# A change to a kernel

A Trainium2 kernel in Tile. Each change is traced through the code before it is run; then its result is given, and at the end why.

## The inputs

From the reference program:

~~~python
kernel_name = 'mk_gnn_resnorm_d1_gnn_160_9e9229'
def setup_inputs(seed: int = 0):
    np.random.seed(seed)
    _w = jnp.asarray
    def _rec_inputs():
        import jax
        import jax.numpy as jnp
        _gk = jax.random.key(seed)
        x = -1.686e-05 + 1 * jax.random.normal(jax.random.fold_in(_gk, 1), (50000, 160), jnp.float32)
        _s = jax.random.randint(jax.random.fold_in(_gk, 2), (800000,), 0, 50000, jnp.int32)
        _d = jax.random.randint(jax.random.fold_in(_gk, 3), (800000,), 0, 50000, jnp.int32)
        _loop = jnp.arange(50000, dtype=jnp.int32)
        src = jnp.concatenate([_s, _d, _loop])
        dst = jnp.concatenate([_d, _s, _loop])
        _o = jnp.argsort(dst, stable=True)
        src = src[_o]
        dst = dst[_o]
        edge_attr_4 = (-0.000107899 + 1.00008 * jax.random.normal(jax.random.fold_in(_gk, 11), (1650000, 4), jnp.float32))
        return x, src, dst, edge_attr_4
    x, src, dst, edge_attr_4 = _rec_inputs()
    def _L0_gnn_setup():
        import jax, jax.numpy as jnp
        import numpy as np
        N, E = (50000, 800000)
        MUL0, MUL1 = (64, 32)
        D = MUL0 + 3 * MUL1
        INV3 = float(1.0 / np.sqrt(3.0))
        INV6 = float(1.0 / np.sqrt(6.0))
        C0 = float(1.0 / np.sqrt(MUL0 + MUL1))
        C1 = float(np.sqrt(3.0 / (MUL0 + 2 * MUL1)))
        LIN_S = float(1.0 / np.sqrt(MUL0))
        LIN_V = float(1.0 / np.sqrt(MUL1))
        key = jax.random.key(seed)
        ks = jax.random.split(key, 10)
        x = jax.random.normal(ks[0], (N, D), dtype=jnp.float32)
        sh = jax.random.normal(ks[1], (E, 4), dtype=jnp.float32)
        edge_index = jax.random.randint(ks[2], (2, E), 0, N, dtype=jnp.int64)
        W1 = jax.random.normal(ks[3], (MUL0, MUL0), dtype=jnp.float32)
        W2 = jax.random.normal(ks[4], (MUL1, MUL0), dtype=jnp.float32)
        W3 = jax.random.normal(ks[5], (MUL0, MUL1), dtype=jnp.float32)
        W4 = jax.random.normal(ks[6], (MUL1, MUL1), dtype=jnp.float32)
        W5 = jax.random.normal(ks[7], (MUL1, MUL1), dtype=jnp.float32)
        Ws = jax.random.normal(ks[8], (MUL0, MUL0), dtype=jnp.float32)
        Wv = jax.random.normal(ks[9], (MUL1, MUL1), dtype=jnp.float32)
        return {'x': x, 'sh': sh, 'W1': W1, 'W2': W2, 'W3': W3, 'W4': W4, 'W5': W5, 'Ws': Ws, 'Wv': Wv, 'edge_index': edge_index}
    _L0_gnn_all = _L0_gnn_setup()
    _L0_gnn_in = {k: v for k, v in _L0_gnn_all.items() if k in ('W1', 'W2', 'W3', 'W4', 'W5', 'Ws', 'Wv', )}
    del _L0_gnn_all
    return {
        "x": x,
        "src": src,
        "dst": dst,
        "edge_attr_4": edge_attr_4,
        "L0_gnn_W1": _L0_gnn_in["W1"],
        "L0_gnn_W2": _L0_gnn_in["W2"],
        "L0_gnn_W3": _L0_gnn_in["W3"],
        "L0_gnn_W4": _L0_gnn_in["W4"],
        "L0_gnn_W5": _L0_gnn_in["W5"],
        "L0_gnn_Ws": _L0_gnn_in["Ws"],
        "L0_gnn_Wv": _L0_gnn_in["Wv"],
    }
~~~

## The kernel

This version passes the check below. Parts that the changes do not touch are left out, as marked.

~~~python
import math
from collections import deque
from contextlib import ExitStack
from functools import partial
import concourse.bass as bass
import concourse.tile as tile
from concourse import mybir
from concourse._compat import with_exitstack
from concourse.bass import ds
from concourse.masks import make_identity
F32 = mybir.dt.float32
I32 = mybir.dt.int32
BF16 = mybir.dt.bfloat16
U8 = mybir.dt.uint8
AF = mybir.ActivationFunctionType
ALU = mybir.AluOpType
AX = mybir.AxisListType
ET = mybir.EngineType
PSUM = bass.MemoryType.PSUM
LANDED = mybir.DependencyInfo(mybir.DependencyClass.Sync, mybir.DependencyReason.DATA)
P = 128
MUL0, MUL1 = 64, 32
D = MUL0 + 3 * MUL1
NK = 4
EPS = 1e-5
HALF = 0.5
# ... lines 27 to 30 left out
LIN_S = 1.0 / math.sqrt(MUL0)
LIN_V = 1.0 / math.sqrt(MUL1)
W = 32
QG = P // W
FB = P // NK
ND = D // FB
PG = 2
SG = 20
HEAD = 100
BP = 2
SB = 4
RP = 128
RS = 16
KM = 31
REST = 70
# ... lines 46 to 49 left out
    nb = n_nodes // nblk
    again = 9
    per_unit = P * n_nodes / n_edges
    group = max(g for g in range(1, 17)
                if g == 1 or (g + 0.2) * per_unit + 1 + 5 * math.sqrt(g * per_unit * per_unit / P) <= W)
# ... lines 55 to 59 left out
    rows = math.ceil((n_edges - eh) / row) + 2
# ... lines 61 to 65 left out
def tile_gnn_resnorm(ctx: ExitStack, tc: tile.TileContext, x, src, dst, attr, W1, W2, W3, W4, W5, Ws, Wv, out, n_edges):
    nc = tc.nc
    N = x.shape[0]
    NBLK, NB, GA, G, NU, NG, L, NH, NR, FAR = plan(N, n_edges)
    EH = NH * G * P
    degree = n_edges / N
    const = ctx.enter_context(tc.tile_pool(name="const", bufs=1))
    dram = ctx.enter_context(tc.tile_pool(name="dram", bufs=1, space=bass.MemoryType.DRAM))
    ident = const.tile([P, P], F32, name="ident")
    make_identity(nc, ident)
    eps_t = const.tile([P, 1], F32, name="eps_t")
    nc.gpsimd.memset(eps_t, EPS * HALF * HALF)
    slots = const.tile([P, P], F32, name="slots")
    nc.gpsimd.iota(slots, pattern=[[1, P]], base=0, channel_multiplier=0, allow_small_or_imprecise_dtypes=True)
    BWh = const.tile([D // 2, 2, NK, D], F32, name="BWh")
    BWk = const.tile([P, ND, D], F32, name="BWk")
    more = const.tile([1, 2], I32, name="more")
    src1 = src.rearrange("(e o) -> e o", o=1)
    xbytes = x.bitcast(U8).rearrange("n f -> (n f)")
    dst1 = dst.rearrange("(e o) -> e o", o=1)
    def weights(wp, psum):
        BS = wp.tile([MUL0, NK, D], F32, name="BS")
        BV = wp.tile([MUL1, 3, NK, D], F32, name="BV")
# ... lines 89 to 91 left out
        for name, w in (("W1", W1), ("W2", W2), ("W3", W3), ("W4", W4), ("W5", W5), ("Ws", Ws), ("Wv", Wv)):
            wsb[name] = wp.tile(list(w.shape), F32, name=name)
            nc.scalar.dma_start(wsb[name], w)
        def product(a, b):
            ra, ca = wsb[a].shape
            cb = wsb[b].shape[1]
            pt = psum.tile([ca, ra], F32, name="pt", tag="misc")
            nc.tensor.transpose(pt, wsb[a], ident[:ra, :ra])
            at = wp.tile([ca, ra], F32, name=f"{a}T")
            nc.vector.tensor_copy(at, pt)
            pp = psum.tile([ra, cb], F32, name="pp", tag="misc")
            nc.tensor.matmul(pp, at, wsb[b], start=True, stop=True)
            return pp
        def vec(rows, i):
            return rows[:, MUL0:D].rearrange("p (w i) -> p w i", i=3)[:, :, i]
        pp = product("W1", "Ws")
        nc.vector.tensor_scalar_mul(BS[:, 0, 0:MUL0], pp, C0 * LIN_S)
# ... lines 109 to 121 left out
        BVd = dram.tile([D, NK * D], F32, name="BVd")
# ... lines 123 to 128 left out
    def norm1(pool, ph, xt, n):
        y = pool.tile([P, D], F32, name="y")
        nc.vector.scalar_tensor_tensor(y[:n], ph, 0.0, xt, op0=ALU.max, op1=ALU.add)
        st = pool.tile([P, 6], F32, name="st")
        nc.vector.bn_stats(st[:n], y[:n])
        mv = pool.tile([P, 2], F32, name="mv")
        nc.vector.bn_aggr(mv[:n], st[:n])
        return y, mv
    def norm2(pool, mv, n):
        rstd = pool.tile([P, 1], F32, name="rstd")
        nc.scalar.activation(rstd[:n], mv[:n, 1:2], AF.Sqrt, bias=eps_t[:n])
        return rstd
    def norm3(o, y, mv, rstd, n):
        nc.vector.reciprocal(rstd[:n], rstd[:n])
        nc.vector.tensor_scalar(o[:n], y[:n], mv[:n, 0:1], rstd[:n], op0=ALU.subtract, op1=ALU.mult)
        return o
    def near(g):
        p = g * G * P
        return p / degree if p <= EH else EH / degree + (p - EH) / (degree - 1)
    nblocks = math.ceil(N / P)
    S = SB * P
    cuts = sorted({0, NH, NG} | {round(i * NG / 10 / SG) * SG for i in range(10)})
    parts = list(zip(cuts, cuts[1:]))
    offs = []
    for g0, g1 in parts:
        t = min((near(g) / N for g in range(g0, g1 + 1)), key=lambda t: abs(t - 0.5))
        offs.append(math.ceil(5 * math.sqrt(n_edges * max(0, t * (1 - t))) / (degree - 1) + 10))
    NSC = math.ceil(NG / SG)
    part_of = [next(i for i, (g0, g1) in enumerate(parts) if g0 <= s * SG < g1) for s in range(NSC)]
    off_of = [offs[i] for i in part_of]
    low = [max(math.floor(near(g)) - off_of[g // SG] - 1, 0) for g in range(NG)]
    low = [min(low[g:g + 2 * SG]) for g in range(NG)]
    high = [min(math.ceil(near(g)) + off_of[g // SG] + 1, N - 1) for g in range(NG)]
    seg_of = [n // S for n in low]
    NSEG = seg_of[-1] + 1
    assert seg_of == sorted(seg_of) and set(seg_of) == set(range(NSEG)) and NSEG * S >= nblocks * P
    TW = max(h - k * S for h, k in zip(high, seg_of)) + W
    first_of = [seg_of.index(k) for k in range(NSEG)]
    last_of = [max(g for g in range(NG) if low[g] < (b + 1) * P) for b in range(nblocks)]
    with tc.tile_pool(name="once", bufs=1) as once, tc.tile_pool(name="raw", bufs=2) as rawp, \
            tc.tile_pool(name="idx", bufs=2) as idxp, tc.tile_pool(name="rows", bufs=4) as rowp, \
            tc.tile_pool(name="ops", bufs=3) as op, tc.tile_pool(name="sums", bufs=3) as sump, \
            tc.tile_pool(name="ring", bufs=2) as ringp, tc.tile_pool(name="node", bufs=3) as np_, \
            tc.tile_pool(name="ahead", bufs=4) as aheadp, tc.tile_pool(name="outs", bufs=3) as outp, \
            tc.tile_pool(name="psC", bufs=1, space=PSUM) as psC, tc.tile_pool(name="psK", bufs=2, space=PSUM) as psK, \
            tc.tile_pool(name="psP", bufs=1, space=PSUM) as psP, tc.tile_pool(name="psA", bufs=3, space=PSUM) as psA, \
            tc.tile_pool(name="psM", bufs=1, space=PSUM) as psM, ExitStack() as later_pools:
        spotp, ownp = (later_pools.enter_context(tc.tile_pool(name=name, bufs=bufs))
                       for name, bufs in (("spot", 3), ("own", 2)))
        extremes = once.tile([P, 2, NSC], F32, name="extremes")
        count_ = once.tile([1, SG], F32, name="count")
        nc.gpsimd.iota(count_, pattern=[[1, SG]], base=0, channel_multiplier=0, allow_small_or_imprecise_dtypes=True)
        dev = once.tile([1, SG], F32, name="dev")
        nc.vector.memset(dev, 0.0)
        bank = psC.tile([P, 4, P], F32, name="bank")
        slotsP = bank[:, 0, :]
        nc.vector.tensor_copy(slotsP, slots)
        shareP, sumP = bank[:, 3, 64:64 + NK], bank[:, 3, 96:96 + BP * P // W]
        dq, loads = nc.sync, nc.scalar
        begun = []
        def load(s):
            q = loads if s else dq
            g0 = s * SG
            n = (min(NG, g0 + SG) - g0) * G
            if g0 >= NH:
                p0 = g0 * G * P - EH
                r6 = rawp.tile([P, P, 2 + NK], F32, name="r6")
                q.dma_start(r6[:n].rearrange("u p c -> u (p c)"),
                             edges[0, p0 * (2 + NK):(p0 + n * P) * (2 + NK)].rearrange("(u q) -> u q", u=n))
                return s, n, None, r6[:n, :, 0], r6[:n, :, 1], r6[:n, :, 2:]
            e = slice(g0 * G * P, (g0 * G + n) * P)
            ri = rawp.tile([P, 2, P], I32, name="ri")
            ra = rawp.tile([P, P, NK], F32, name="ra")
            q.dma_start(ri[:n, 0, :], src1[e].rearrange("(u p) o -> u (p o)", p=P))
            q.dma_start(ri[:n, 1, :], dst1[e].rearrange("(u p) o -> u (p o)", p=P))
            q.dma_start(ra[:n].rearrange("u p k -> u (p k)"), attr[e].rearrange("(u p) k -> u (p k)", p=P))
            return s, n, ri, None, None, ra[:n]
        def cast(loaded):
            s, n, ri, sf, df, af = loaded
            if ri is not None:
                rf = rawp.tile([P, 2, P], F32, name="rf")
                begun.append(nc.scalar.copy(rf[:n], ri[:n]))
                sf, df = rf[:n, 0, :], rf[:n, 1, :]
            return s, n, sf, df, af
        spot_of, spots_of, ring = {}, {}, {}
        def aim(s, ng, baseB):
            gs, off = slice(s * SG, s * SG + ng), off_of[s]
            g0, g1 = parts[part_of[s]]
            each = near(g0 + 1) - near(g0)
            center = idxp.tile([1, SG], I32, name="center")
            nc.vector.tensor_scalar(center, count_, each, near(g0) + (gs.start - g0) * each, op0=ALU.mult, op1=ALU.add)
            to = idxp.tile([1, SG], F32, name="to")
            nc.vector.scalar_tensor_tensor(to[:, :ng], center[:, :ng], float(-off), baseB[0:1, :ng], op0=ALU.add, op1=ALU.max)
            nc.vector.scalar_tensor_tensor(to[:, :ng], center[:, :ng], float(off), to[:, :ng], op0=ALU.add, op1=ALU.min)
            off_ = idxp.tile([1, SG], F32, name="off_")
            nc.vector.tensor_tensor(off_[:, :ng], baseB[0:1, :ng], to[:, :ng], op=ALU.not_equal)
            nc.vector.tensor_tensor(dev[:, :ng], dev[:, :ng], off_[:, :ng], op=ALU.add)
            spot = spotp.tile([1, SG], I32, name="spot")
            for k in sorted(set(seg_of[gs])):
                u = [g - gs.start for g in range(gs.start, gs.stop) if seg_of[g] == k]
                r = slice(u[0], u[-1] + 1)
                nc.vector.tensor_scalar(spot[:, r], to[:, r], float(-k * S), 0.0, op0=ALU.add, op1=ALU.max)
            spots_of[s] = spot
        def find(g):
            if g not in spot_of:
                s, u = g // SG, g % SG
                n = min(SG // 2, NG - g)
                _, v = nc.values_load_multi_w_load_instructions(
                    spots_of[s][0:1, u:u + n], engines=[ET.DVE], min_val=0, max_val=TW - W,
                    skip_runtime_bounds_check_because="held within bounds")
                for i in range(n):
                    k = seg_of[g + i]
                    spot_of[g + i] = nc.s_assert_within(v[i], low[g + i] - k * S, high[g + i] - k * S,
                                                        skip_runtime_bounds_check_because="held within bounds")
            return spot_of.pop(g)
        def place(cast_):
            s, n, sf, df, af = cast_
            ng = n // G
            first = idxp.tile([P, SG], F32, name="first")
            nc.vector.tensor_scalar(first[:n], starts[:n], df[:, 0:1], None, op0=ALU.mult)
            yield 1
            nc.tensor.matmul(bank[:, 3, :ng], ones[:n], first[:n, :ng], start=True, stop=True)
            baseB = idxp.tile([P, SG], F32, name="baseB")
            nc.vector.tensor_scalar(baseB[:, :ng], bank[:, 3, :ng], float(N - 1), None, op0=ALU.min)
            aim(s, ng, baseB)
            yield 1
            pi = bank[:, 1:3, :]
            nc.tensor.transpose(pi[:, 0, :n], sf, ident[:n, :n])
            nc.tensor.transpose(pi[:, 1, :n], df, ident[:n, :n])
            yield 1.5
            pk = psK.tile([P, NK, P], F32, name="pk")
            for k in range(NK):
                begun.append(nc.tensor.transpose(pk[:, k, :n], af[:, :, k], ident[:n, :n]))
                yield 0.75
            si = idxp.tile([P, P], I32, name="si")
            nc.vector.tensor_scalar(si[:, :n], pi[:, 0, :n], 0.0, float(N - 1), op0=ALU.max, op1=ALU.min)
            rel = idxp.tile([P, P], F32, name="rel")
            nc.vector.scalar_tensor_tensor(
                rel[:, :n].rearrange("p (g j) -> p g j", j=G), pi[:, 1, :n].rearrange("p (g j) -> p g j", j=G),
                float(N - 1), baseB[:, :ng].unsqueeze(2).to_broadcast([P, ng, G]),
                op0=ALU.min, op1=ALU.subtract)
            nc.vector.tensor_reduce(extremes[:, 0, s:s + 1], rel[:, :n], axis=AX.X, op=ALU.min)
            begun.append(nc.vector.tensor_reduce(extremes[:, 1, s:s + 1], rel[:, :n], axis=AX.X, op=ALU.max))
            placed[s] = si, rel, pk
        def gather(placed, u, n):
            xg = rowp.tile([P, PG * G, D], F32, name="xg")
            for j in range(n):
                nc.gpsimd.indirect_dma_start(
                    out=xg[:, j, :], out_offset=None, in_=x,
                    in_offset=bass.IndirectOffsetOnAxis(ap=placed[0][:, u + j:u + j + 1], axis=0))
            return [xg[:, j, :] for j in range(n)]
        def spread(placed, u, n):
            si, rel, pk = placed
            hot = op.tile([P, PG * G, W], F32, name="hot")
            nc.vector.tensor_tensor(hot[:, :n], slotsP[:, 0:W].unsqueeze(1).to_broadcast([P, n, W]),
                                    rel[:, u:u + n].unsqueeze(2).to_broadcast([P, n, W]), op=ALU.is_equal)
            ha = op.tile([P, PG * G, NK, W], F32, name="ha")
            nc.vector.tensor_tensor(ha[:, :n], hot[:, :n].unsqueeze(2).to_broadcast([P, n, NK, W]),
                                    pk[:, :, u:u + n].rearrange("p k u -> p u k").unsqueeze(3)
                                    .to_broadcast([P, n, NK, W]), op=ALU.mult)
            return ha
        written = {"misc": [], "ps": []}
        def fresh(kind):
            written[kind].append([])
        def wrote(kind, ins):
            ws = written[kind]
            for old in ws[-4] if kind == "ps" and len(ws) > 3 else []:
                tc.declare_no_dep(ins.ins, old, reason="its reader has waited for it")
            ws[-1].append(ins.ins)
            return ins
        def group_sums(p, rows, ha):
            ps = psA.tile([P, PG, D], F32, name="ps")
            fresh("ps")
            for j, xr in enumerate(rows):
                mm = nc.tensor.matmul(ps[:, j // G, :], ha[:, j].rearrange("p k w -> p (k w)"), xr,
                                      start=j % G == 0, stop=j % G == G - 1)
                if j % G == 0:
                    wrote("ps", mm)
                else:
                    written["ps"][-1].append(mm.ins)
                yield ps
        def turn_sums(p, ps):
            s, g, ng = pairs[p]
            at = sump.tile([P, PG, ND, W], F32, name="sums")
            nc.vector.transpose(at[:, :ng], ps[:, :ng].rearrange("p g (b f) -> p g b f", f=FB))
            for i in range(ng):
                k = seg_of[g + i]
                if k and g + i == first_of[k]:
# ... lines 317 to 320 left out
                here = ring[k][:, :, ds(find(g + i), W)]
                nc.vector.tensor_tensor(here, here, at[:, i], op=ALU.add)
        halves = ((0, L // 2), (L // 2, L))
        C = 2 + NK
        npacks = math.ceil(NR / RP)
        real = math.ceil((n_edges - EH) / L)
        LW = math.ceil(L / W) * W
        def row_start(r):
            lo, hi = (math.floor(r * L * (1 - 1 / degree)) - 2 * FAR - 2, math.ceil(r * L * (1 - 1 / degree)) + 2 * FAR + 2)
            return (max(lo, 0), hi if r else 0), (max(math.floor((EH + r * L) / degree) - FAR - 2, 0),
                                                  math.ceil((EH + r * L) / degree) + FAR + 2)
        edges = dram.tile([1, (row_start(NR - 1)[0][1] + L) * C], F32, name="edges")
        selves = dram.tile([1, (row_start(NR - 1)[1][1] + W) * NK], F32, name="selves")
        edge_bytes = edges.bitcast(U8).rearrange("o f -> (o f)")
        self_bytes = selves.bitcast(U8).rearrange("o f -> (o f)")
        rows_stored = [0]
        def row_table(tmp):
            NT = npacks * RP
            raw = tmp.tile([1, NT], I32, name="raw")
            at = tmp.tile([1, NT], F32, name="at")
            node = tmp.tile([1, NT], F32, name="node")
            nc.vector.memset(raw[:, NR:], 0)
            with nc.allow_non_contiguous_dma(reason="one number of each row"):
                dq.dma_start(raw[:, :NR], dst[EH:EH + NR * L].rearrange("(o r e) -> o r e", o=1, e=L)[:, :, 0])
            nz = math.ceil((row_start(0)[1][1] + W) / P)
            zeros = tmp.tile([P, nz * NK], F32, name="zeros")
            nc.vector.memset(zeros, 0.0)
            dq.dma_start(selves[0, 0:P * nz * NK].rearrange("(p f) -> p f", p=P), zeros)
            nc.gpsimd.iota(at, pattern=[[L, NT]], base=0, channel_multiplier=0, allow_small_or_imprecise_dtypes=True)
            most, least = math.ceil(EH / degree) + FAR, max(math.floor(EH / degree) - FAR, 0)
            nc.vector.tensor_scalar(node, raw, float(N), float(-most), op0=ALU.min, op1=ALU.add)
            nc.vector.scalar_tensor_tensor(node, at, 1 / degree, node, op0=ALU.mult, op1=ALU.min)
            nc.vector.tensor_scalar(node, node, float(most - least), None, op0=ALU.add)
            nc.vector.scalar_tensor_tensor(node, at, 1 / degree, node, op0=ALU.mult, op1=ALU.max)
            nc.vector.tensor_scalar(node, node, float(least), None, op0=ALU.add)
            nc.vector.tensor_copy(spots[:, :NT], node)
            nc.vector.tensor_copy(node, spots[:, :NT])
            nc.vector.scalar_tensor_tensor(at, at, node[:, 0:1], node, op0=ALU.add, op1=ALU.subtract)
            moved = raw.bitcast(F32)
            nc.vector.scalar_tensor_tensor(moved[:, :NR], raw[:, :NR], float(N), node[:, :NR],
                                           op0=ALU.min, op1=ALU.subtract)
            nc.vector.tensor_reduce(strayed[0:1, 0:1], moved[:, :NR], axis=AX.X, op=ALU.min)
            nc.vector.tensor_reduce(strayed[0:1, 1:2], moved[:, :NR], axis=AX.X, op=ALU.max)
            by_round = spots.rearrange("o (c j t i) -> o c j t i", c=npacks, j=RS, t=2)
            for t, (what, width) in enumerate(((at, C), (node, NK))):
                nc.vector.tensor_scalar(by_round[:, :, :, t, :],
                                        what.rearrange("o (c i j) -> o c j i", c=npacks, j=RS), float(4 * width), None,
                                        op0=ALU.mult)
        def pack(c):
# ... lines 370 to 374 left out
            def read():
                T["pri"] = pri = packp.tile([P, 2, L + 1], I32, name="pri")
                T["pra"] = pra = packp.tile([P, LW, NK], F32, name="pra")
                loads.dma_start(pri[:n, 0, :L], src1[e].rearrange("(r e) o -> r (e o)", e=L))
                loads.dma_start(pri[:n, 1, :L], dst1[e].rearrange("(r e) o -> r (e o)", e=L))
                loads.dma_start(pri[:n, 1, L:], dst1[e0 + L:e0 + L + n * L].rearrange("(r e) o -> r (e o)", e=L)[:, 0:1])
                loads.dma_start(pra[:n, :L].rearrange("r e k -> r (e k)"), attr[e].rearrange("(r e) k -> r (e k)", e=L))
            def begin():
                T["prow"] = rows = packp.tile([P, L + 1, C], F32, name="prow")
# ... lines 384 to 386 left out
                T["marks"] = psP.tile([P, 512], F32, name="marks")
                T["cum"] = packp.tile([P, L + 1], F32, name="cum")
                T["hit"] = packp.tile([P, L], F32, name="hit")
                T["mine"] = packp.tile([P, W, NK], F32, name="mine")
# ... lines 391 to 395 left out
            def count(h, a, e):
                rows, m, cum, hit = T["prow"], T["marks"][:n], T["cum"], T["hit"][:, a:e]
                q = slice(0, e - a)
                nc.scalar.copy(m[:, q], T["pri"][:n, 0, a:e])
                nc.vector.tensor_tensor(hit[:n, q], m[:, q], rows[:n, a:e, 1], op=ALU.is_equal)
                nc.vector.tensor_tensor(m[:, q], m[:, q], rows[:n, a + 1:e + 1, 1], op=ALU.not_equal)
                nc.vector.tensor_tensor(m[:, q], m[:, q], hit[:n, q], op=ALU.mult)
                nc.vector.tensor_tensor_scan(cum[:n, a + 1:e + 1], m[:, q], limit[:n].to_broadcast([n, e - a]),
                                             cum[:n, a:a + 1], op0=ALU.add, op1=ALU.min)
            def mark(h, a, e):
                rows, m, cum, far = T["prow"], T["marks"][:n], T["cum"], T["far"]
                q = slice(0, e - a)
                nc.vector.scalar_tensor_tensor(m[:, q], cum[:n, a:e], float(KM), m[:, q], op0=ALU.is_lt, op1=ALU.mult)
                nc.vector.scalar_tensor_tensor(far[:n, a:e], m[:, q], 0.0, cum[:n, a + 1:e + 1],
                                               op0=ALU.is_equal, op1=ALU.mult)
                nc.vector.tensor_tensor(m[:, q], m[:, q], cum[:n, a + 1:e + 1], op=ALU.mult)
            def examine(h, a, e):
                rows, m, wk = T["prow"], T["marks"][:n], T["hit"][:, a:e]
                q = slice(0, e - a)
                col = slice(2 * c + h, 2 * c + h + 1)
                nc.vector.scalar_tensor_tensor(wk[:n, q], rows[:n, a:e, 1], rows[:n, 0, 1:2], m[:, q],
                                               op0=ALU.subtract, op1=ALU.subtract)
                nc.vector.scalar_tensor_tensor(wk[:n, q], wk[:n, q], 1.0, m[:, q], op0=ALU.add, op1=ALU.mult)
                nc.vector.tensor_reduce(packed[:n, 0, col], wk[:n, q], axis=AX.X, op=ALU.min)
                nc.vector.tensor_reduce(packed[:n, 1, col], wk[:n, q], axis=AX.X, op=ALU.max)
            def aim(h, a, e):
                m, to = T["marks"][:n], T["hit"].bitcast(I32)[:n, a:e]
                q = slice(0, e - a)
                nc.vector.tensor_tensor(to, place_[:n, a:e], m[:, q], op=ALU.subtract)
                nc.vector.tensor_scalar(to, to, W - 1, W, op0=ALU.bitwise_and, op1=ALU.bitwise_or)
                nc.vector.scalar_tensor_tensor(to, m[:, q], 0.0, to, op0=ALU.is_gt, op1=ALU.mult)
            for h, (a, e_) in enumerate(halves):
                steps += [partial(f, h, a, e_) for f in (count, mark, examine, aim)]
            def close():
                rows, cum = T["prow"], T["cum"]
                nc.vector.scalar_tensor_tensor(counts[:n, 0, c:c + 1], cum[:n, L:L + 1], rows[:n, 0, 1:2], rows[:n, L, 1:2],
                                               op0=ALU.add, op1=ALU.subtract)
                f = max(0, min(n, real - 1 - r0))
                if f:
                    nc.vector.tensor_copy(counts[:f, 1, c:c + 1], cum[:f, L:L + 1])
            steps.append(close)
            def shift(b, far, what, last):
                d = 1 << b
                less, m = T["less"], T["marks"]
                mi = m[:n].bitcast(I32)
                for a, e in halves:
# ... lines 442 to 453 left out
                    yield
            def moves(far, what, all_):
                bits = KM.bit_length()
                for b in range(bits):
                    yield from shift(b, T[far].bitcast(I32), T[what], b == bits - 1 and not all_)
            def pick(a, e):
                m = T["marks"][:n, 0:e - a]
                nc.vector.tensor_scalar(m, T["hit"].bitcast(I32)[:n, a:e], float(W), None, op0=ALU.is_equal)
                pra = T["pra"][:n, a:e]
                nc.vector.tensor_tensor(pra, pra, m.unsqueeze(2).to_broadcast([n, e - a, NK]), op=ALU.mult)
            def collect():
                nc.vector.tensor_reduce(T["mine"][:n], T["pra"][:n].rearrange("p (m w) k -> p w k m", w=W),
                                        axis=AX.X, op=ALU.add)
            for far, what, all_ in (("hit", "pra", True), ("far", "prow", False)):
                g = moves(far, what, all_)
                steps += [partial(next, g, None)] * (4 * KM.bit_length() - (0 if all_ else 2))
                if all_:
                    steps += [partial(pick, a, e_) for a, e_ in halves] + [collect]
            steps += [None, None]
            steps += [None, None]
            def store(head, j):
                m = len(range(j, n, RS))
                if not m:
                    return
                ni = RP // RS
                i0 = (c * RS + j) * 2 * ni
# ... lines 480 to 483 left out
                for i in range(m):
                    p = j + i * RS
                    (lo, hi), (nlo, nhi) = row_start(r0 + p)
                    v = nc.s_assert_within(spot[i], lo * 4 * C, hi * 4 * C,
                                           skip_runtime_bounds_check_because="held within bounds")
                    put(edge_bytes, v, T["prow"][p:p + 1, :W if head else L, :])
                    if r0 + p < real:
                        v = nc.s_assert_within(spot[ni + i], nlo * 4 * NK, nhi * 4 * NK,
                                               skip_runtime_bounds_check_because="held within bounds")
                        put(self_bytes, v, T["mine"][p:p + 1, :W // 2 if head else W, :])
            def put(mem, at, what):
                size = 4 * what.shape[1] * what.shape[2]
                dq.dma_start(mem[ds(at, size)].rearrange("(o f) -> o f", o=1),
                             what.bitcast(U8).rearrange("p e c -> p (e c)"))
            def stored():
                rows_stored[0] = r0 + n
            for head, j in [(False, j) for j in range(RS)] + [(True, 0)]:
                steps += [partial(store, head, j), None]
            return steps + [stored] + [None] * REST
        def rows_of(b):
            nb = min(P, N - b * P)
            return nb, slice(b * P, b * P + nb)
        def together(b):
            bs = list(range(b // BP * BP, min(nblocks, b // BP * BP + BP)))
            return bs if all(rows_of(i)[0] == P for i in bs) else [b]
        def ahead(bs):
            nb = rows_of(bs[0])[0]
            n0, n1 = rows_of(bs[0])[1].start, rows_of(bs[-1])[1].stop
            xt = aheadp.tile([P, BP, D], F32, name="xt")
            loads.dma_start(xt[:nb, :len(bs)], x[n0:n1, :].rearrange("(h n) d -> n h d", h=len(bs)))
            return [(xt[:, h],) for h in range(len(bs))]
        def begin_segment(k):
            ring[k] = ringp.tile([P, ND, TW], F32, name="ring")
            own = own_blocks(k)
            end = min((own[-1][-1] + 1) * P, nblocks * P) - k * S if own else 0
            nc.vector.memset(ring[k][:, :, end:], 0.0)
        def own_blocks(k):
            if min((k + 1) * S, N) <= row_start(0)[1][0]:
                return []
            return [list(range(b, min(b + BP, nblocks))) for b in range(k * SB, min((k + 1) * SB, nblocks), BP)]
        def ask_own(k, bs, got, part):
            n0, n1 = rows_of(bs[0])[1].start, rows_of(bs[-1])[1].stop
            assert rows_stored[0] == NR or row_start(rows_stored[0])[1][0] >= n1
            n = n1 - n0
            nq = next(q for q in range(math.ceil(n / W), n + 1) if n % q == 0)
            m = n // nq
            assert nq <= BP * P // W
            if part == 0:
                xr = ownp.tile([P, BP * P // W, D], F32, name="xr")
                sa = ownp.tile([P, BP * P // W, NK], F32, name="sa")
# ... lines 534 to 537 left out
            xr, sa, _ = got
            r = slice(part * W, part * W + m)
            loads.dma_start(xr[r, :nq].rearrange("p q d -> p (q d)"), x[n0:n1, :].rearrange("(w q) d -> w (q d)", q=nq))
            shares = selves[0, n0 * NK:n1 * NK].rearrange("(w f) -> w f", w=m)
            if m < W:
                loads.dma_start(sa[r, :nq].rearrange("p q k -> p (q k)"), shares)
            elif part == 0:
                loads.dma_start(sa[:, :nq].rearrange("p q k -> p (q k)"),
                                shares.unsqueeze(0).to_broadcast([NK, W, nq * NK]))
        def set_own(k, bs, got):
            xr, sa, nq = got
            nc.vector.tensor_tensor(sa[:, :nq], sa[:, :nq], shareP.unsqueeze(1).to_broadcast([P, nq, NK]), op=ALU.mult)
            nc.vector.tensor_reduce(sumP[:, :nq], sa[:, :nq], axis=AX.X, op=ALU.add)
            nc.vector.tensor_tensor(xr[:, :nq], xr[:, :nq], sumP[:, :nq].unsqueeze(2).to_broadcast([P, nq, D]), op=ALU.mult)
            c0 = bs[0] * P - k * S
            c1 = (bs[-1] + 1) * P - k * S
            assert c0 + nq * W <= TW
            nc.vector.transpose(ring[k][:, :, c0:c0 + nq * W].rearrange("p b (w q) -> p q b w", q=nq),
                                xr[:, :nq].rearrange("p q (b f) -> p q b f", f=FB))
            if c0 + nq * W < c1:
                nc.vector.memset(ring[k][:, :, c0 + nq * W:c1], 0.0)
        def block(b, xt, ph):
            nb, row = rows_of(b)
            k, c0 = b // SB, b % SB * P
            for i in range(ND):
                wrote("misc", nc.tensor.matmul(ph[:nb], ring[k][:, i, c0:c0 + nb], BWk[:, i, :],
                                               start=i == 0, stop=i == ND - 1))
                yield 1
            return norm1(np_, ph[:nb], xt[:nb], nb)
        pairs = [(s, g, min(PG, NG - g, (s + 1) * SG - g)) for s in range(NSC)
                 for g in range(s * SG, min(NG, (s + 1) * SG), PG)]
        ones = once.tile([P, P], F32, name="ones")
        nc.vector.memset(ones, 1.0)
        starts = once.tile([P, SG], F32, name="starts")
        nc.gpsimd.iota(starts, pattern=[[G, SG]], base=0, channel_multiplier=-1, allow_small_or_imprecise_dtypes=True)
        nc.vector.tensor_scalar(starts, starts, 0.0, None, op0=ALU.is_equal)
        placed = {}
        for _ in place(cast(load(0))):
            pass
        first_ones = [begun[0].ins, begun[-2].ins, begun[-1].ins]
        strayed = once.tile([P, 2], F32, name="strayed")
        nc.vector.memset(strayed, 0.0)
        spots = once.tile([1, 2 * npacks * RP], I32, name="spots")
        limit = once.tile([P, 1], F32, name="limit")
        nc.vector.memset(limit, float(KM))
        quarter = once.tile([P, NK], F32, name="quarter")
        of_k = once.tile([P, NK], F32, name="of_k")
        nc.gpsimd.iota(quarter, pattern=[[-W, NK]], base=0, channel_multiplier=1, allow_small_or_imprecise_dtypes=True)
        nc.vector.tensor_scalar(of_k, quarter, 0.0, None, op0=ALU.is_ge)
        nc.vector.scalar_tensor_tensor(shareP, quarter, float(W), of_k, op0=ALU.is_lt, op1=ALU.mult)
        none = once.tile([P, 1], I32, name="none")
        nc.vector.memset(none, 0)
        packed = once.tile([P, 2, 2 * npacks], F32, name="packed")
        counts = once.tile([P, 2, npacks], F32, name="counts")
        nc.vector.memset(packed, 0.0)
        nc.vector.memset(counts[:, 0], 0.0)
        nc.vector.memset(counts[:, 1], float(W))
        place_ = once.tile([P, L], F32, name="place")
        later = {}
        tasks, credit = deque(), [0.0]
        def after_pair(p, f, *args):
            later.setdefault(p, []).append((f, args))
        def hand_over(p):
            for f, args in later.pop(p, []):
                tasks.append((f, args))
        def work(more_):
            credit[0] = min(credit[0] + more_, more_)
            while tasks and credit[0] > 0:
                if isinstance(tasks[0], tuple):
                    f, args = tasks[0]
                    tasks[0] = f(*args) or iter(())
                cost = next(tasks[0], None)
                if cost is None:
                    tasks.popleft()
                else:
                    credit[0] -= cost
        of_nodes, resid, rstds, outs, sums_of = {}, {}, {}, {}, {}
        def do_ahead(b):
            bs = together(b)
            if b == bs[0]:
                of_nodes.update(zip(bs, ahead(bs)))
        def do_block(b):
            bs = together(b)
            if b == bs[0]:
                sums_of[b] = psM.tile([P, BP, D], F32, name="phb", tag="misc")
                fresh("misc")
            resid[b] = yield from block(b, *of_nodes.pop(b), sums_of[bs[0]][:, b - bs[0]])
        def do_root(b):
            rstds[b] = norm2(np_, resid[b][1], rows_of(b)[0])
        def do_store(b):
            bs = together(b)
            if b == bs[0]:
                outs[b] = outp.tile([P, BP, D], F32, name="o")
            norm3(outs[bs[0]][:, b - bs[0]], *resid.pop(b), rstds.pop(b), rows_of(b)[0])
        def do_send(b):
            bs = together(b)
            if b == bs[-1]:
                n0, n1 = rows_of(bs[0])[1].start, rows_of(b)[1].stop
                loads.dma_start(out[n0:n1, :].rearrange("(h n) d -> n h d", h=len(bs)),
                             outs.pop(bs[0])[:rows_of(b)[0], :len(bs)])
        def do_cast(s):
            raws[s] = cast(raws[s])
        def do_place(s):
            yield from place(raws.pop(s))
        def flag(i, most):
            return nc.values_load(more[0:1, i:i + 1], min_val=0, max_val=most,
                                  skip_runtime_bounds_check_because="0 or the number of passes")
        def examine_all():
            checks = ((extremes[:, 0], ALU.min, 0.0, ALU.is_lt), (extremes[:, 1], ALU.max, W - 1.0, ALU.is_gt),
# ... lines 647 to 651 left out
            worst = once.tile([P, len(checks)], F32, name="worst")
            wrong = once.tile([P, len(checks)], F32, name="wrong")
            nc.vector.memset(wrong, 0.0)
            for i, (what, op, limit, cmp) in enumerate(checks):
                r = slice(0, what.shape[0])
                nc.vector.tensor_reduce(worst[r, i:i + 1], what, axis=AX.X, op=op)
                nc.vector.tensor_scalar(wrong[r, i:i + 1], worst[r, i:i + 1], float(limit), None, op0=cmp)
            bad = once.tile([P, 1], F32, name="bad")
            nc.vector.tensor_reduce(bad, wrong, axis=AX.X, op=ALU.max)
            pb = psM.tile([1, 1], F32, name="pb", tag="misc")
            fresh("misc")
            nc.tensor.matmul(pb, bad, ones[:, 0:1], start=True, stop=True)
            nc.vector.tensor_scalar(more[:, 0:1], pb, 1.0, None, op0=ALU.min)
            nc.vector.tensor_scalar(more[:, 1:2], pb, 1.0, float(NB), op0=ALU.min, op1=ALU.mult)
        def read_flags():
            flags.extend((flag(0, 1), flag(1, NB)))
        START = 2
# ... lines 669 to 672 left out
        for i in range(npacks):
            first = next(s for s in range(NH // SG, NSC)
                         if min(NG, (s + 1) * SG) * G * P - EH > row_start(i * RP)[0][0])
            own = next((k for k in range(NSEG) if min((k + 1) * S, N) > row_start(i * RP)[1][0] and own_blocks(k)), NSEG - 1)
            due.append(min((first - 1) * per - 1, first_of[own] // PG - 9))
            packs.append(pack(i))
# ... lines 679 to 695 left out
        for p, (s, g, ng) in enumerate(pairs):
# ... lines 697 to 725 left out
            if p == START - 2:
                with ExitStack() as behind, tc.tile_pool(name="begin", bufs=1) as beginp:
# ... lines 728 to 730 left out
            if p == START - 1:
                with ExitStack() as behind, tc.tile_pool(name="table", bufs=1) as tablep:
# ... lines 733 to 737 left out
                packp = later_pools.enter_context(tc.tile_pool(name="pack", bufs=1))
# ... lines 739 to 744 left out
    JU = NU // P
    mm_d = dram.tile([2, NU], F32, name="mm_d")
    tab_d = dram.tile([2, NB], I32, name="tab_d")
    tab = const.tile([1, 2, NB], I32, name="tab")
    base = const.tile([P, NB], F32, name="base")
    CB = math.ceil(NB / P)
    while NB % CB:
        CB += 1
    PB = NB // CB
    SEG = JU * max(s for s in range(1, 17) if P % s == 0)
    once_more, blocks = flags
    with tc.tile_pool(name="up", bufs=1) as up, tc.tile_pool(name="us", bufs=2) as us, tc.For_i(0, once_more, 1):
        nc.gpsimd.iota(base, pattern=[[NBLK, NB]], base=0, channel_multiplier=0, allow_small_or_imprecise_dtypes=True)
        dall = up.tile([P, JU, P], I32, name="dall")
        mm = up.tile([P, 2, JU], F32, name="mm")
# ... lines 760 to 763 left out
        lob = up.tile([PB, CB], F32, name="lob")
        hib = up.tile([PB, CB], F32, name="hib")
        nc.gpsimd.iota(lob, pattern=[[NBLK, CB]], base=0, channel_multiplier=NBLK * CB,
                       allow_small_or_imprecise_dtypes=True)
        nc.gpsimd.iota(hib, pattern=[[NBLK, CB]], base=NBLK, channel_multiplier=NBLK * CB,
                       allow_small_or_imprecise_dtypes=True)
        nseg = NU // SEG
        far = up.tile([PB, 2, CB, nseg], F32, name="far2")
        for s in range(nseg):
            seg = us.tile([PB, 2, SEG], F32, name="seg")
            nc.sync.dma_start(seg, mm_d[:, s * SEG:(s + 1) * SEG].unsqueeze(0).to_broadcast([PB, 2, SEG]))
            num = us.tile([PB, 2, SEG], F32, name="num")
# ... lines 776 to 779 left out
            for c in range(CB):
                hit = us.tile([PB, SEG], F32, name="hit")
                nc.vector.tensor_scalar(hit, seg[:, 1], lob[:, c:c + 1], None, op0=ALU.is_ge)
                nc.vector.scalar_tensor_tensor(hit, seg[:, 0], hib[:, c:c + 1], hit, op0=ALU.is_lt, op1=ALU.mult)
                at = us.tile([PB, 2, SEG], F32, name="at")
                nc.vector.tensor_mul(at, num, hit.unsqueeze(1).to_broadcast([PB, 2, SEG]))
                nc.vector.tensor_reduce(far[:, :, c, s], at, axis=AX.X, op=ALU.max)
        ends = up.tile([PB, 2, CB], F32, name="ends")
        nc.vector.tensor_reduce(ends, far, axis=AX.X, op=ALU.max)
        f = up.tile([PB, CB], F32, name="f")
        nc.vector.tensor_scalar(f, ends[:, 0], -1.0, float(NU), op0=ALU.mult, op1=ALU.add)
        nc.vector.tensor_tensor(f, f, ends[:, 1], op=ALU.min)
        ti = up.tile([PB, 2, CB], I32, name="ti")
# ... lines 793 to 796 left out
    def table(row, b):
        return nc.values_load(tab[0:1, row, ds(b, 1)], engines=mybir.ALL_ENGINES, min_val=0, max_val=NU - GA + 1,
                              skip_runtime_bounds_check_because="computed here, as a number of units")
    with tc.tile_pool(name="edges2", bufs=2) as ep, tc.tile_pool(name="ops2", bufs=2) as op, \
            tc.tile_pool(name="node2", bufs=1) as np_, tc.tile_pool(name="psA2", bufs=2, space=PSUM) as psA, \
            tc.tile_pool(name="psF2", bufs=1, space=PSUM) as psF:
        with tc.For_i(0, blocks, 1) as b:
            u0 = table(0, b)
            u1 = table(1, b)
            acc = np_.tile([NBLK, NK, D], F32, name="acc")
            nc.vector.memset(acc, 0.0)
            with tc.For_i(u0, u1, GA) as u:
                u = nc.s_assert_within(u, 0, NU - GA, skip_runtime_bounds_check_because="below u1")
                s_t = ep.tile([P, GA], I32, name="s_t")
                d_t = ep.tile([P, GA], I32, name="d_t")
                a_t = ep.tile([P, GA, NK], F32, name="a_t")
# ... lines 813 to 816 left out
                rel = ep.tile([P, GA], F32, name="rel2")
                nc.vector.tensor_scalar(rel, d_t, base[:, ds(b, 1)], None, op0=ALU.subtract)
                xg = op.tile([P, GA, D], F32, name="xg2")
# ... lines 820 to 823 left out
                hot = op.tile([P, GA, NBLK], F32, name="hotb")
                nc.vector.tensor_tensor(hot, slots[:, :NBLK].unsqueeze(1).to_broadcast([P, GA, NBLK]),
                                        rel.unsqueeze(2).to_broadcast([P, GA, NBLK]), op=ALU.is_equal)
                xa = op.tile([P, GA, NK, D], F32, name="xa")
                nc.vector.tensor_mul(xa, xg.unsqueeze(2).to_broadcast([P, GA, NK, D]),
                                     a_t.unsqueeze(3).to_broadcast([P, GA, NK, D]))
                ps = psA.tile([NBLK, 2, 512], F32, name="ps2")
# ... lines 831 to 837 left out
            for h in range(2):
                pt = psF.tile([D // 2, NK, P], F32, name="pt2")
                for k in range(NK):
                    nc.tensor.transpose(pt[:, k, :NBLK], acc[:, k, h * (D // 2):(h + 1) * (D // 2)], ident[:NBLK, :NBLK])
                at = np_.tile([D // 2, NK, NBLK], F32, name=f"ac{h}")
                nc.scalar.copy(at, pt[:, :, :NBLK])
                parts.append(at)
            ph = psF.tile([NBLK, D], F32, name="ph2")
# ... lines 846 to 851 left out
            xt = np_.tile([NBLK, D], F32, name="xt2")
            nc.scalar.dma_start(xt, x[row, :])
            y, mv = norm1(np_, ph, xt, NBLK)
            o = np_.tile([P, D], F32, name="o")
            norm3(o, y, mv, norm2(np_, mv, NBLK), NBLK)
            nc.scalar.dma_start(out[row, :], o[:NBLK])
_WEIGHTS = ["L0_gnn_W1", "L0_gnn_W2", "L0_gnn_W3", "L0_gnn_W4", "L0_gnn_W5", "L0_gnn_Ws", "L0_gnn_Wv"]
def kernel(**inputs):
# ... lines 860 to 863 left out
    src, dst, attr = (np.asarray(inputs[k]) for k in ("src", "dst", "edge_attr_4"))
# ... lines 865 to 875 left out
    args = [nc.dram_tensor(name, a.shape, mybir.dt.from_np(a.dtype), kind="ExternalInput").ap()
            for name, a in arrays.items()]
    out = nc.dram_tensor("out_0", x.shape, F32, kind="ExternalOutput").ap()
# ... lines 879 to 883 left out
~~~

## The check

Each version is built for the chip and then run in the instruction-level simulator with its race detector on. The run must end, and the outputs must be finite and agree with the reference within bounds. A version can fail by a data race, a semaphore race, a deadlock, NaN or inf, wrong values, a read of memory that it has not written, or a refusal by the build. The simulator fills memory that was never written with NaN and refuses most reads of bytes that still belong to an earlier tile. Tile gives a tile its slot at its first write; tiles of one tag take their slots in the order in which the code first writes them, while other ready work may be reordered; a deadlock over slots is found when the kernel is built.

## Change 1, to the kernel above

~~~diff
--- before.py
+++ after.py
@@ -186,30 +186,54 @@
         shareP, sumP = bank[:, 3, 64:64 + NK], bank[:, 3, 96:96 + BP * P // W]
         dq, loads = nc.sync, nc.scalar
         begun = []
+        raw = {}
+        for name, shape, t in (("ri", [P, 2, P // W, W], I32), ("fi", [P, 1], I32), ("ra", [P, P // W, W, NK], F32),
+                               ("r6", [P, P // W, W, 2 + NK], F32), ("fd", [P, 1], F32)):
+            raw[name] = [once.tile(shape, t, name=f"{name}{i}") for i in range(2)]
+            for it in raw[name]:
+                nc.vector.memset(it, 0)
         def load(s):
-            q = loads if s else dq
+            qs = [loads] * NK if s else [dq, loads] * (NK // 2)
             g0 = s * SG
-            n = (min(NG, g0 + SG) - g0) * G
+            ng = min(NG, g0 + SG) - g0
+            n = ng * G
+            nb = next(b for b in range(math.ceil(n / W), n + 1) if n % b == 0)
+            nl = n // nb
+            def fetch(to, what, c):
+                rows = what.rearrange("(l b q) -> l b q", l=nl, b=nb)
+                for i, q in enumerate(qs):
+                    q.dma_start(to(slice(i * W, i * W + nl)), rows[:, :, i * W * c:(i + 1) * W * c])
+            def fetch_first(to, what, at, c):
+                firsts = what.rearrange("(g q) -> g q", g=ng)[:, at:at + 1]
+                with nc.allow_non_contiguous_dma(reason="one number of each group"):
+                    for i, q in enumerate(qs):
+                        q.dma_start(to[i * W:i * W + ng], firsts)
             if g0 >= NH:
                 p0 = g0 * G * P - EH
-                r6 = rawp.tile([P, P, 2 + NK], F32, name="r6")
-                q.dma_start(r6[:n].rearrange("u p c -> u (p c)"),
-                             edges[0, p0 * (2 + NK):(p0 + n * P) * (2 + NK)].rearrange("(u q) -> u q", u=n))
-                return s, n, None, r6[:n, :, 0], r6[:n, :, 1], r6[:n, :, 2:]
+                r6 = raw["r6"][s % 2]
+                fd = raw["fd"][s % 2]
+                e = edges[0, p0 * (2 + NK):(p0 + n * P) * (2 + NK)]
+                fetch_first(fd, e, 1, 2 + NK)
+                fetch(lambda r: r6[r, :nb].rearrange("l b e c -> l b (e c)"), e, 2 + NK)
+                return s, n, nb, None, None, fd, r6[:, :nb, :, 0:2].rearrange("p b e c -> p c b e"), r6[:, :nb, :, 2:]
             e = slice(g0 * G * P, (g0 * G + n) * P)
-            ri = rawp.tile([P, 2, P], I32, name="ri")
-            ra = rawp.tile([P, P, NK], F32, name="ra")
-            q.dma_start(ri[:n, 0, :], src1[e].rearrange("(u p) o -> u (p o)", p=P))
-            q.dma_start(ri[:n, 1, :], dst1[e].rearrange("(u p) o -> u (p o)", p=P))
-            q.dma_start(ra[:n].rearrange("u p k -> u (p k)"), attr[e].rearrange("(u p) k -> u (p k)", p=P))
-            return s, n, ri, None, None, ra[:n]
+            ri = raw["ri"][s % 2]
+            ra = raw["ra"][s % 2]
+            fi = raw["fi"][s % 2]
+            fetch(lambda r: ri[r, 0, :nb], src1[e].rearrange("e o -> (e o)"), 1)
+            fetch(lambda r: ri[r, 1, :nb], dst1[e].rearrange("e o -> (e o)"), 1)
+            fetch_first(fi, dst1[e].rearrange("e o -> (e o)"), 0, 1)
+            fetch(lambda r: ra[r, :nb].rearrange("l b e k -> l b (e k)"), attr[e].rearrange("e k -> (e k)"), NK)
+            return s, n, nb, ri, fi, None, None, ra[:, :nb]
         def cast(loaded):
-            s, n, ri, sf, df, af = loaded
+            s, n, nb, ri, fi, fd, ef, af = loaded
             if ri is not None:
-                rf = rawp.tile([P, 2, P], F32, name="rf")
-                begun.append(nc.scalar.copy(rf[:n], ri[:n]))
-                sf, df = rf[:n, 0, :], rf[:n, 1, :]
-            return s, n, sf, df, af
+                rf = rawp.tile([P, 2, P // W, W], F32, name="rf")
+                fd = raw["fd"][s % 2]
+                nc.scalar.copy(fd, fi)
+                begun.append(nc.scalar.copy(rf[:, :, :nb], ri[:, :, :nb]))
+                ef = rf[:, :, :nb]
+            return s, n, nb, fd, ef, af
         spot_of, spots_of, ring = {}, {}, {}
         def aim(s, ng, baseB):
             gs, off = slice(s * SG, s * SG + ng), off_of[s]
@@ -242,24 +266,20 @@
                                                         skip_runtime_bounds_check_because="held within bounds")
             return spot_of.pop(g)
         def place(cast_):
-            s, n, sf, df, af = cast_
+            s, n, nb, fd, ef, af = cast_
             ng = n // G
-            first = idxp.tile([P, SG], F32, name="first")
-            nc.vector.tensor_scalar(first[:n], starts[:n], df[:, 0:1], None, op0=ALU.mult)
-            yield 1
-            nc.tensor.matmul(bank[:, 3, :ng], ones[:n], first[:n, :ng], start=True, stop=True)
-            baseB = idxp.tile([P, SG], F32, name="baseB")
-            nc.vector.tensor_scalar(baseB[:, :ng], bank[:, 3, :ng], float(N - 1), None, op0=ALU.min)
+            baseB = idxp.tile([P, W], F32, name="baseB")
+            nc.vector.transpose(baseB, fd.to_broadcast([P, W]))
+            nc.vector.tensor_scalar(baseB[:, :ng], baseB[:, :ng], float(N - 1), None, op0=ALU.min)
             aim(s, ng, baseB)
             yield 1
             pi = bank[:, 1:3, :]
-            nc.tensor.transpose(pi[:, 0, :n], sf, ident[:n, :n])
-            nc.tensor.transpose(pi[:, 1, :n], df, ident[:n, :n])
-            yield 1.5
+            nc.vector.transpose(pi[:, :, :nb * W].rearrange("p c (l b) -> p c b l", b=nb), ef)
+            yield 1
             pk = psK.tile([P, NK, P], F32, name="pk")
-            for k in range(NK):
-                begun.append(nc.tensor.transpose(pk[:, k, :n], af[:, :, k], ident[:n, :n]))
-                yield 0.75
+            begun.append(nc.vector.transpose(pk[:, :, :nb * W].rearrange("p k (l b) -> p k b l", b=nb),
+                                             af.rearrange("p b e k -> p k b e")))
+            yield 1
             si = idxp.tile([P, P], I32, name="si")
             nc.vector.tensor_scalar(si[:, :n], pi[:, 0, :n], 0.0, float(N - 1), op0=ALU.max, op1=ALU.min)
             rel = idxp.tile([P, P], F32, name="rel")
@@ -568,9 +588,6 @@
                  for g in range(s * SG, min(NG, (s + 1) * SG), PG)]
         ones = once.tile([P, P], F32, name="ones")
         nc.vector.memset(ones, 1.0)
-        starts = once.tile([P, SG], F32, name="starts")
-        nc.gpsimd.iota(starts, pattern=[[G, SG]], base=0, channel_multiplier=-1, allow_small_or_imprecise_dtypes=True)
-        nc.vector.tensor_scalar(starts, starts, 0.0, None, op0=ALU.is_equal)
         placed = {}
         for _ in place(cast(load(0))):
             pass
~~~

### Trace

1. Hunks in diff order.
 - Raw buffers: `raw[...]` holds two fixed `once` tiles each for ri, fi, ra, r6 and fd, zeroed on VectorE and picked by `s % 2`.
 - `load`: four quadrant DMAs per array, plus `fetch_first` into partitions `i*W..i*W+ng`. The tuple becomes eight items.
 - `cast`: copies fi to fd and ri to rf, in the new shape.
 - `place`: the `first` product, the matmul into bank row 3 and six PE transposes go. VectorE transposes write baseB, `pi` (bank rows 1 and 2) and `pk` (psK).
 - The `starts` tile is removed.

2. Sizes. N = 50000 and 1650000 edges give per_unit = 128*50000/1650000 = 3.879. For g=6: 24.05+1+4.2 = 29.25, within 32. For g=7: 27.93+1+4.54 = 33.5, over. If plan adds no further limit, G = 6, so a full segment has ng = 20, n = 120. nb starts at ceil(120/32) = 4, 120 % 4 = 0, so nb = 4 and nl = 30.

3. Does each DMA put the right edge in the right place? `rows` is [30, 4, 128*c], and the slice for i takes `i*32*c:(i+1)*32*c`. Partition i*32+l, block b, element a holds edge i*32+a of unit l*4+b. For l=0, b=1, i=2, a=5 that is unit 1, edge 69. The destination `ri[r, 0, :nb]` is [30, 4, 32]. For ra, `(e k)` merges 32*4 contiguous elements to [30, 4, 128]; for r6 it is [30, 4, 192]. Shapes agree.

4. Does the VectorE transpose undo this? Its output view is "p c (l b) -> p c b l", giving [128, 2, 4, 32] against the same input shape. In quadrant i, out[i*32+a, c, b, l] = in[i*32+l, c, b, a]. The example lands on partition 69, column 0*4+1 = 1: edge on partitions, unit on columns, as the PE transpose produced. Last unit: l=29, b=3 gives column 119. For pk the input is "p k b e", giving pk[edge, k, unit], which `spread` reads. The Trainium skill says a VectorE transpose works on 32x32 blocks, and here every block stays within its quadrant.

5. Columns 120..127 come from l = 30 and 31, which no DMA fills. Do they bring NaN? `nc.vector.memset(it, 0)` writes all of every raw tile first, and the cast copies all 128 partitions of `ri[:, :, :nb]`. A shorter last segment leaves older finite rows there. Consumers read `:n` only, and n = nl*nb is at most nb*32. No unwritten byte is read.

6. Base of each group. `fetch_first` views the segment as (g q) with q = 6*128*c and takes column `at`. The first destination is index 0 of dst and index 1 of the (src, dst, attr) record; the old `r6[:n, :, 1]` was df, so at=1 agrees. It writes fd rows i*32..i*32+19 for all four i. `nc.vector.transpose(baseB, fd.to_broadcast([P, W]))` gives out[i*32+a, g] = fd[i*32+g], the first node of group g on every partition. Columns 20..31 are finite and unused. `aim` reads baseB[0:1, :20] and rel reads `baseB[:, :ng]`; both are present.

7. In the int path fd is written by `nc.scalar.copy(fd, fi)`, and fi has been zeroed and loaded. In the r6 path cast skips the copy and the DMA has written fd. Both names exist before use. `ef` is None only in the int path, where cast sets it from rf.

8. Are the new operands legal? pi and pk are PSUM tiles with 4-byte elements, which the Trainium skill requires of a VectorE write to PSUM. Inputs are fp32 SBUF or a stride-0 broadcast, with three free dims at most, as in `set_own`. Each output lies in a single 2 KiB bank: pk is 4*128*4 = 2048 bytes. Input and output dtypes match.

9. Bank conflicts: `bank` previously took PE writes. Now slotsP, pi, shareP and sumP are touched in the printed lines by VectorE alone. pk is written and read by VectorE. The tracked dependencies order these, and the removed matmul takes its own waits with it. The `declare_no_dep` in `wrote` concerns ps matmuls only, whose reader `turn_sums` is unchanged.

10. Reuse of fixed buffers. Could load(s+2) be written in the code before place(s) reads raw[s%2]? That would have place(s) read segment s+2's data without a race report. The pair loop is left out. One printed hint is `due.append(min((first - 1) * per - 1, ...))`: rows for segment `first` must be stored just before pair (first-1)*per, which puts load(first) at the start of turn first-1, when segment first-2 has been worked through. place(s) must be complete by turn s, since `spread` reads placed[s]. This points to load(s+2) after place(s), though the exact line is unseen. At the change to r6 the fd slot passes from cast(s) to load(s+2), under the same order. Overlap at run time is held by access tracking on the tile.

11. The last segment: n = 6*ng. ng=9 gives 54, nb=2, nl=27. ng=16 gives 96, nb=3, nl=32. ng=17 gives 102: 4 and 5 do not divide it, so nb=6, beyond the four blocks of the tile. ng=19 gives 114, again nb=6. Two of twenty remainders of NG would break the slice, and NG comes from plan, partly left out. NH//SG and `cuts` suggest NH is aligned to SG. This stays a small open risk.

12. `first_ones` takes begun[0], begun[-2], begun[-1]. begun now holds the scalar copy, the pk transpose and the reduce, so the indices exist, but [-2] is now a VectorE instruction. Its use is left out. If it orders later work behind these, the PE loses one ordering edge, while data dependencies stay tracked.

13. Space: ri, ra and r6 move from two pool slots each to two fixed tiles each, at equal bytes. fi and fd add four small tiles; `first` (two slots) and `starts` leave; baseB grows by 48 bytes a tile. The sum is about level.

14. Name capture: `raw` in row_table is a local of that function. `starts` has no other printed use, and `ones` stays for `examine_all`. `t` and `name` are not read later in the enclosing scope.

15. Weighing. Layout, first values, zero fill and legality all close on printed lines. The riskiest new access is the reuse of raw[...][s % 2] by load(s+2), held by the turn order that `due` implies. Next is nb=6 for an unlucky NG. The forecast is a pass.

Verdict before the run: it passes the check (chance of passing: 80 in 100).

### Result

The version passed the check.

## Why change 1 passed

A near version read memory that it had not written, or went out of bounds:

~~~text
RuntimeError: Attempt to read data for sbuf tensor ri_134 (id: 16) accessed memory that's partially uninitialized
~~~

From that version to this one:

~~~diff
--- before.py
+++ after.py
@@ -187,4 +187,10 @@
         dq, loads = nc.sync, nc.scalar
         begun = []
+        raw = {}
+        for name, shape, t in (("ri", [P, 2, P // W, W], I32), ("fi", [P, 1], I32), ("ra", [P, P // W, W, NK], F32),
+                               ("r6", [P, P // W, W, 2 + NK], F32), ("fd", [P, 1], F32)):
+            raw[name] = [once.tile(shape, t, name=f"{name}{i}") for i in range(2)]
+            for it in raw[name]:
+                nc.vector.memset(it, 0)
         def load(s):
             qs = [loads] * NK if s else [dq, loads] * (NK // 2)
@@ -205,6 +211,6 @@
             if g0 >= NH:
                 p0 = g0 * G * P - EH
-                r6 = rawp.tile([P, P // W, W, 2 + NK], F32, name="r6")
-                fd = rawp.tile([P, 1], F32, name="fd")
+                r6 = raw["r6"][s % 2]
+                fd = raw["fd"][s % 2]
                 e = edges[0, p0 * (2 + NK):(p0 + n * P) * (2 + NK)]
                 fetch_first(fd, e, 1, 2 + NK)
@@ -212,7 +218,7 @@
                 return s, n, nb, None, None, fd, r6[:, :nb, :, 0:2].rearrange("p b e c -> p c b e"), r6[:, :nb, :, 2:]
             e = slice(g0 * G * P, (g0 * G + n) * P)
-            ri = rawp.tile([P, 2, P // W, W], I32, name="ri")
-            ra = rawp.tile([P, P // W, W, NK], F32, name="ra")
-            fi = rawp.tile([P, 1], I32, name="fi")
+            ri = raw["ri"][s % 2]
+            ra = raw["ra"][s % 2]
+            fi = raw["fi"][s % 2]
             fetch(lambda r: ri[r, 0, :nb], src1[e].rearrange("e o -> (e o)"), 1)
             fetch(lambda r: ri[r, 1, :nb], dst1[e].rearrange("e o -> (e o)"), 1)
@@ -224,5 +230,5 @@
             if ri is not None:
                 rf = rawp.tile([P, 2, P // W, W], F32, name="rf")
-                fd = rawp.tile([P, 1], F32, name="fd")
+                fd = raw["fd"][s % 2]
                 nc.scalar.copy(fd, fi)
                 begun.append(nc.scalar.copy(rf[:, :, :nb], ri[:, :, :nb]))
~~~

The riskiest place is what the 32x32 transposes read. With G = 6 a full segment has n = 120, so `nb` = 4 and `nl` = 30. The DMAs fill only `slice(i * W, i * W + nl)`, partitions 0 to 29 of each quadrant, and partitions 30 and 31 get no edge data. Yet `nc.scalar.copy(rf[:, :, :nb], ri[:, :, :nb])` reads all 128 partitions, and the transposes read whole blocks.

`for it in raw[name]: nc.vector.memset(it, 0)` fills every byte of both fixed tiles once. Later loads overwrite only the loaded rows, so the others keep finite values. They land in columns 120 to 127, outside the `:n` that consumers read.

In the near version `ri` was a fresh `rawp.tile` with no memset. Its message names `ri_134` as "partially uninitialized". The reader is likely that scalar copy, the printed full-partition read of `ri`; the message does not name it. The older kernel copied `rf[:n], ri[:n]`, where every row had been loaded.

The rule, that for these instructions no unwritten byte may be read, comes from the message and the stated check. The Trainium skill supports only the 32x32 block form of the VectorE transpose.

On a chip. No chip run of this version is shown, and a pass in the simulator leaves that open.

The trace in hindsight. Step 5 decided it: it found l = 30 and 31 unfilled and closed them with the memset and the `:n` reads. 

Recounted: 30 rows in 4 blocks give 120; `nb` is 6 for ng = 17 (102) and 19 (114), and no other ng up to 20 exceeds 4. `baseB` grows by 12 * 4 = 48 bytes.

Step 10 inferred the reuse order from `due`, with the pair loop left out. Steps 2 and 11 rested on parts of `plan` left out, and step 12 on the unseen use of `first_ones`. The pass settles these for this input only: the build and its space, the reuse order, and a last segment whose `nb` fits. Other sizes are not run.

To carry over. When row-limited copies or PE transposes give way to whole-partition copies and 32x32 VectorE transposes, compare the rows each DMA fills in every quadrant with the rows the new instructions read. Check too that the padding is written first and its results stay outside what consumers read.
